# A change to a kernel

A Trainium2 kernel in Tile for eight cores. Each change is traced through the code before it is run; then its result is given, and at the end why.

## The inputs

From the reference program:

~~~python
kernel_name = 'mk_sandwich_d1_jaxref_r4_1c79d3'
~~~

The reference program's inputs, by name, type and shape, before any split over the cores:

~~~text
L0_attn_hidden_states: bfloat16 [4, 1024, 256]
L0_attn_Wq: bfloat16 [256, 256]
L0_attn_Wk: bfloat16 [256, 256]
L0_attn_fc1_w: bfloat16 [16, 1]
L0_attn_fc1_b: bfloat16 [16]
L0_attn_fc2_w: bfloat16 [256, 16]
L0_attn_fc2_b: bfloat16 [256]
L0_ffn_gate_w: bfloat16 [256, 8]
L0_ffn_gate_b: bfloat16 [8]
L0_ffn_w1: bfloat16 [8, 256, 1024]
L0_ffn_b1: bfloat16 [8, 1024]
L0_ffn_w2: bfloat16 [8, 1024, 256]
L0_ffn_b2: bfloat16 [8, 256]
~~~

## The kernel

This version passes the check below.

~~~python
import numpy as np
import ml_dtypes
import concourse.bass as bass
from concourse import mybir
from concourse.libnrt import (
    TRN2_NUM_CORES_PER_NODE,
    PhysicalAddress,
    get_dma_mask_from_physical,
    logical_to_physical_core_id,
)
from concourse.kernels.custom_comms.operand import DstId, remote_transfer
F32 = mybir.dt.float32
F16 = mybir.dt.float16
I32 = mybir.dt.int32
BF = mybir.dt.bfloat16
U32 = mybir.dt.uint32
AF = mybir.ActivationFunctionType
OP = mybir.AluOpType
EPS = 1e-5
NEG = -1e30
def input_shard_spec():
    return {"L0_attn_hidden_states": (("core_a", "core_b"), None, None)}
def _plan(node):
    phys = [logical_to_physical_core_id(lg, node, trn_type="TRN2") for lg in range(TRN2_NUM_CORES_PER_NODE)]
    plan = {}
    for lg, ps in enumerate(phys):
        chip = phys[lg - lg % 8 : lg - lg % 8 + 8]
        masks = [get_dma_mask_from_physical(p, chip[0]) for p in chip]
        plan[ps] = (lg % 8, chip[0], masks[lg % 8], sum(bin(m).count("1") for m in masks))
    return plan
def _tables():
    d = 256
    inv = (np.float32(32.0) ** (-np.arange(0, d, 2, dtype=np.float32) / np.float32(d))).astype(np.float32)
    pos = np.arange(1024, dtype=np.float32)
    ang = (inv[:, None] * pos[None, :]).astype(np.float32)
    return (
        np.cos(ang).astype(ml_dtypes.bfloat16),
        np.sin(ang).astype(ml_dtypes.bfloat16),
    )
def _consts():
    cos, sin = _tables()
    qi, oi, ki = np.meshgrid(np.arange(128), np.arange(2), np.arange(128), indexing="ij")
    order = np.arange(1024).reshape(4, 128, 2).transpose(0, 2, 1)
    rope = np.stack([t.astype(np.float32)[:, order] for t in (cos, sin)], axis=1)
    dyn = np.zeros((2, 128, 1280), np.float32)
    for c in range(2):
        dyn[c, :, 0:256] = np.where(2 * ki + oi <= 2 * qi + c, 0.0, NEG).reshape(128, 256)
        dyn[c, :, 256:1280] = rope[:, :, :, c].reshape(128, 1024)
    rope = np.ascontiguousarray(rope.reshape(128, 2048)).astype(ml_dtypes.bfloat16)
    dyn = dyn.astype(ml_dtypes.bfloat16)
    mats = np.zeros((128, 384), np.float32)
    mats[:, 0:128] = np.eye(128)
    mats[:, 128:256] = np.triu(np.ones((128, 128)), 1)
    mats[:, 256:384] = 1.0
    mats = mats.astype(ml_dtypes.bfloat16)
    iota = np.broadcast_to(np.arange(1, 513, dtype=np.float16)[None], (128, 512))
    io = np.zeros((128, 16), np.float32)
    io[:, 0:8] = np.arange(8)[None]
    io[:, 8:16] = np.arange(128)[:, None] + 128 * np.arange(8)[None]
    raw = np.concatenate([np.ascontiguousarray(iota).view(np.int16), io.view(np.int16)], axis=1)
    return dyn, rope, mats, np.ascontiguousarray(raw).view(ml_dtypes.bfloat16)
def kernel(tc, ins, outs):
    nc = tc.nc
    x = ins["L0_attn_hidden_states"]
    out = outs[0]
    wq, wk = ins["L0_attn_Wq"], ins["L0_attn_Wk"]
    fc1w, fc1b = ins["L0_attn_fc1_w"], ins["L0_attn_fc1_b"]
    fc2w, fc2b = ins["L0_attn_fc2_w"], ins["L0_attn_fc2_b"]
    gw, gb = ins["L0_ffn_gate_w"], ins["L0_ffn_gate_b"]
    w1, b1, w2, b2 = ins["L0_ffn_w1"], ins["L0_ffn_b1"], ins["L0_ffn_w2"], ins["L0_ffn_b2"]
    ET = mybir.EngineType
    dyn_np, rope_np, mats_np, raw_np = _consts()
    dyn_d = nc.inline_tensor(dyn_np, name="c_dyn")
    rope_d = nc.inline_tensor(rope_np, name="c_rope")
    mats_d = nc.inline_tensor(mats_np, name="c_mats")
    raw_d = nc.inline_tensor(raw_np, name="c_raw")
    import contextlib
    with contextlib.ExitStack() as es:
        P = es.enter_context(tc.sbuf_pool(name="pers", bufs=1))
        att = contextlib.ExitStack()
        W = att.enter_context(tc.sbuf_pool(name="work", bufs=2))
        def st(shape, dt, name):
            return P.tile(shape, dt, name=name)
        xa = [W.tile([128, 2, 2, 256], BF, name=f"x{h}", bufs=1) for h in range(2)]
        xv = x[0].rearrange("(i p o) d -> p i o d", o=2, p=128)
        for h in range(2):
            nc.sync.dma_start(out=xa[h][:], in_=xv[:, 2 * h : 2 * h + 2])
        def xtile(j):
            return xa[j // 4][:, (j % 4) // 2, j % 2]
        c = nc.sync.snap(nc.sync.partition_id() % 2)
        xo = st([128, 4, 256], BF, "xo")
        cst = st([128, 384], BF, "cst")
        nc.scalar.dma_start(out=cst[:], in_=mats_d[:, :])
        ident, UT, ONE = cst[:, 0:128], cst[:, 128:256], cst[:, 256:384]
        wqk = st([128, 2, 2, 256], BF, "wqk")
        nc.scalar.dma_start(out=wqk[:, 0], in_=wk[:, :].rearrange("(h p) d -> p h d", p=128))
        nc.scalar.dma_start(out=wqk[:, 1], in_=wq[:, :].rearrange("(h p) d -> p h d", p=128))
        cst2 = W.tile([128, 2048], BF, name="cst2", bufs=1)
        cs = cst2[:].rearrange("p (k j q) -> p k j q", k=2, q=128)
        rope_v = rope_d[:, :].rearrange("p (k j q) -> p k j q", k=2, q=128)
        nc.sync.dma_start(out=cs[:, :, 0:4], in_=rope_v[:, :, 0:4])
        dyn = st([128, 1280], BF, "dyn")
        nc.sync.dma_start(out=dyn[:], in_=dyn_d[:, :, :][bass.ds(c, 1)][0])
        nc.sync.dma_start(out=cs[:, :, 4:8], in_=rope_v[:, :, 4:8])
        maskt = dyn[:, 0:256]
        csq = dyn[:, 256:1280].rearrange("p (k i q) -> p k i q", k=2, q=128)
        nc.sync.dma_start(
            out=xo[:], in_=x[0].rearrange("(i p o) d -> o p i d", o=2, p=128)[bass.ds(c, 1)][0]
        )
        fw = st([128, 2, 113], BF, "fw")
        nc.gpsimd.memset(fw[:], 0.0)
        fws = st([128, 2, 17], BF, "fws")
        nc.gpsimd.dma_start(out=fws[:, :, 0:16], in_=fc2w[:, :].rearrange("(h p) k -> p h k", p=128))
        nc.gpsimd.dma_start(out=fws[:, :, 16:17], in_=fc2b[:].rearrange("(h p k) -> p h k", p=128, k=1))
        gwt = st([128, 2, 8], BF, "gwt")
        nc.gpsimd.dma_start(out=gwt[:], in_=gw[:, :].rearrange("(h p) e -> p h e", p=128))
        f1 = st([128, 2, 16], BF, "f1")
        nc.gpsimd.dma_start(out=f1[:, 0], in_=fc1w[:, :].rearrange("a b -> b a").partition_broadcast(128))
        nc.gpsimd.dma_start(out=f1[:, 1], in_=fc1b[:].partition_broadcast(128))
        gbt = st([128, 8], BF, "gbt")
        nc.gpsimd.dma_start(out=gbt[:], in_=gb[:].partition_broadcast(128))
        b1r = st([80, 128], BF, "b1r")
        nc.gpsimd.dma_start(out=b1r[0:64], in_=b1[:, :].rearrange("e (f p) -> (e f) p", p=128))
        nc.gpsimd.dma_start(out=b1r[64:80], in_=b2[:, :].rearrange("e (h p) -> (e h) p", p=128))
        w1t = [st([128, 2, 1024], BF, f"w1t{e}") for e in range(8)]
        w2t = [st([128, 8, 256], BF, f"w2t{e}") for e in range(8)]
        raw = st([128, 544], BF, "raw")
        for e in range(8):
            nc.sync.dma_start(out=w1t[e][:], in_=w1[e].rearrange("(h p) f -> p h f", p=128))
            nc.sync.dma_start(out=w2t[e][:], in_=w2[e].rearrange("(f p) d -> p f d", p=128))
            if e == 0:
                nc.sync.dma_start(out=raw[:], in_=raw_d[:, :])
        iota = raw[:, 0:512].bitcast(F16)
        iot = raw[:, 512:544].bitcast(F32)
        io8 = iot[:, 0:8]
        zz = st([128, 512], BF, "zz")
        nc.vector.memset(zz[:], 0.0)
        mhalf = st([128, 8], F32, "mhalf")
        nc.gpsimd.memset(mhalf[:], -0.5)
        H = [st([128, 113], BF, f"H{i}") for i in range(4)]
        for i in range(4):
            nc.vector.memset(H[i][:], 0.0)
            nc.vector.memset(H[i][:, 64:65], 1.0)
            nc.vector.memset(H[i][:, 112:113], 1.0)
        Fm = st([113, 264], BF, "Fm")
        nc.vector.memset(Fm[:], 0.0)
        onesf = st([128, 8], F32, "onesf")
        nc.vector.memset(onesf[:], 1.0)
        epst = st([128, 1], F32, "epst")
        nc.vector.memset(epst[:], EPS)
        every = [st([128, 8, 256], BF, f"every{i}") for i in range(4)]
        yT = st([128, 2, 1536], BF, "yT")
        yes = [st([128, 2, 512], BF, f"ye{k}") for k in range(2)]
        nc.vector.memset(yes[0][:], 0.0)
        nc.vector.memset(yes[1][:], 0.0)
        def rstd(out_ap, var_ap, n, name, pool):
            t = pool.tile([128, n], F32, name=name + "ln", bufs=4)
            nc.scalar.activation(out=t[:], in_=var_ap, func=AF.Ln, bias=epst[:, 0:1])
            nc.scalar.activation(out=out_ap, in_=t[:], func=AF.Exp, scale=-0.5)
        def junk(n, cols=512):
            for _ in range(n):
                nc.tensor.matmul(jk[:, 0:cols], zz[:, 0:128], zz[:, 0:cols], start=True, stop=True)
        xnT = [st([128, 2, 512], BF, f"xnT{g}") for g in range(2)]
        wT = [st([128, 2, 256], BF, f"wT{k}") for k in range(2)]
        kT = [st([128, 2, 512], BF, f"kT{g}") for g in range(2)]
        qT = [st([128, 2, 256], BF, f"qT{g}") for g in range(2)]
        xoT = [st([128, 2, 256], BF, f"xoT{p}") for p in range(2)]
        rawx = st([128, 4, 8], F32, "rawx")
        nG = st([128, 8], F32, "nG")
        oacc = [st([128, 1], F32, f"oacc{i}") for i in range(4)]
        x1 = [st([128, 256], F32, f"x1{i}") for i in range(4)]
        hib = st([128, 4, 256], BF, "hib")
        c2 = st([128, 4], F32, "c2")
        lg = [st([128, 8], F32, f"lg{i}") for i in range(4)]
        mx = st([128, 4, 8], F32, "mx")
        mi = st([128, 4, 8], U32, "mi")
        b1c = st([128, 80], F32, "b1c")
        b2c = b1c[:, 64:80]
        with tc.psum_pool(name="psA", bufs=2) as PS, tc.manual_schedule(
            engines={ET.PE, ET.Activation, ET.DVE, ET.Pool}
        ):
            nc.scalar.preload_act_table_set("natural_log_exp_and_others")
            cP = nc.tensor.snap(nc.tensor.partition_id() % 2)
            jk = PS.tile([128, 512], F32, name="jk", tag="sc")
            junk(8)
            def wload(k):
                pt = PS.tile([128, 2, 256], BF, name="pt", tag="tp")
                for dh in range(2):
                    for ih in range(2):
                        nc.tensor.transpose(
                            pt[:, ih, dh * 128 : (dh + 1) * 128],
                            wqk[:, k, dh, ih * 128 : (ih + 1) * 128],
                            ident,
                        )
                nc.scalar.copy(out=wT[k][:], in_=pt[:])
            mvs, rs = {}, {}
            def ln1_stats(p):
                mv = W.tile([128, 2, 2], F32, name="l1mv", bufs=4)
                s6 = W.tile([128, 2, 6], F32, name="l1s6", bufs=4)
                for t in range(2):
                    nc.vector.bn_stats(out=s6[:, t], in_=xtile(2 * p + t))
                for t in range(2):
                    nc.vector.bn_aggr(out=mv[:, t], in_=s6[:, t])
                r = W.tile([128, 2], F32, name="l1r", bufs=4)
                rstd(r[:], mv[:, :, 1], 2, "l1", W)
                mvs[p], rs[p] = mv, r
            def ln1_apply(p):
                mv, r = mvs[p], rs[p]
                pt = PS.tile([128, 2, 256], BF, name="ptx", tag="tp")
                for t in range(2):
                    xn = W.tile([128, 256], BF, name="xn", bufs=4)
                    nc.vector.tensor_scalar(
                        out=xn[:], in0=xtile(2 * p + t), scalar1=mv[:, t, 0:1], scalar2=r[:, t : t + 1],
                        op0=OP.subtract, op1=OP.mult,
                    )
                    for h in range(2):
                        nc.tensor.transpose(
                            pt[:, h, t * 128 : (t + 1) * 128], xn[:, h * 128 : (h + 1) * 128], ident
                        )
                nc.scalar.copy(out=xnT[p // 2][:, :, (p % 2) * 256 : (p % 2 + 1) * 256], in_=pt[:])
            kr, qr = {}, {}
            def kproj(g):
                kr[g] = W.tile([128, 2, 512], BF, name="kr")
                for dh in range(2):
                    pk = PS.tile([128, 512], F32, name="pk", tag="pj")
                    for ih in range(2):
                        nc.tensor.matmul(
                            pk[:], wT[0][:, ih, dh * 128 : (dh + 1) * 128], xnT[g][:, ih],
                            start=(ih == 0), stop=(ih == 1),
                        )
                    nc.scalar.copy(out=kr[g][:, dh], in_=pk[:])
            def qproj(g):
                qr[g] = W.tile([128, 2, 256], BF, name="qr")
                pk = PS.tile([128, 2, 256], F32, name="pk", tag="pj")
                for dh in range(2):
                    for ih in range(2):
                        own = xnT[g][:, ih].rearrange("p (i o q) -> p o i q", o=2, q=128)[:, bass.ds(cP, 1)][:, 0]
                        nc.tensor.matmul(
                            pk[:, dh], wT[1][:, ih, dh * 128 : (dh + 1) * 128], own,
                            start=(ih == 0), stop=(ih == 1),
                        )
                nc.scalar.copy(out=qr[g][:], in_=pk[:])
            def rope(dst, src, cosap, sinap, shape, eng=None):
                eng = eng or nc.vector
                a = W.tile([128] + shape, BF, name="ra", tag="ra%d" % len(shape))
                b = W.tile([128] + shape, BF, name="rb", tag="rb%d" % len(shape))
                eng.tensor_mul(out=a[:], in0=src, in1=cosap)
                eng.tensor_mul(out=b[:], in0=src, in1=sinap)
                eng.tensor_sub(out=dst[:, 0], in0=a[:, 0], in1=b[:, 1])
                eng.tensor_add(out=dst[:, 1], in0=a[:, 1], in1=b[:, 0])
            def krope(g):
                t = [
                    cs[:, k, 4 * g : 4 * g + 4, :].rearrange("p j q -> p (j q)").unsqueeze(1).to_broadcast([128, 2, 512])
                    for k in range(2)
                ]
                rope(kT[g][:], kr[g][:], t[0], t[1], [2, 512])
            def qrope(g, eng=None):
                t = [
                    csq[:, k, 2 * g : 2 * g + 2, :].unsqueeze(1).to_broadcast([128, 2, 2, 128])
                    for k in range(2)
                ]
                v = lambda ap: ap.rearrange("p h (i q) -> p h i q", q=128)
                rope(v(qT[g][:]), v(qr[g][:]), t[0], t[1], [2, 2, 128], eng)
            def rawT(p):
                px = PS.tile([128, 2, 256], BF, name="px", tag="pj")
                for t in range(2):
                    for h in range(2):
                        nc.tensor.transpose(
                            px[:, h, t * 128 : (t + 1) * 128], xo[:, 2 * p + t, h * 128 : (h + 1) * 128], ident
                        )
                nc.scalar.copy(out=xoT[p][:], in_=px[:])
            ln1_stats(0)
            ln1_stats(1)
            wload(0)
            junk(1)
            ln1_apply(0)
            junk(1)
            ln1_stats(2)
            ln1_apply(1)
            ln1_stats(3)
            wload(1)
            kproj(0)
            ln1_apply(2)
            qproj(0)
            ln1_apply(3)
            def score(i):
                nfull = 256 * i + 256
                ps = PS.tile([128, 1024], F32, name="ps", tag="sc")
                for b0 in range(0, nfull, 512):
                    n = min(512, nfull - b0)
                    last = b0 + n == nfull
                    for dh in range(2):
                        nc.tensor.matmul(
                            ps[:, b0 : b0 + n], qT[i // 2][:, dh, (i % 2) * 128 : (i % 2 + 1) * 128],
                            kT[b0 // 512][:, dh, 0:n], start=(dh == 0), stop=(dh == 1),
                        )
                        if last and dh == 0:
                            nc.tensor.matmul(
                                ps[:, 256 * i : 256 * i + 256], ident, maskt, start=False, stop=False,
                                skip_group_check=True,
                            )
                ex = W.tile([128, 1024], BF, name="ex")
                nc.scalar.activation(
                    out=ex[:, :nfull], in_=ps[:, :nfull], func=AF.Exp, scale=1.0 / 16, accum_out=oacc[i][:]
                )
            krope(0)
            kproj(1)
            qrope(0)
            qproj(1)
            krope(1)
            qrope(1)
            nc.gpsimd.tensor_copy(out=fw[:, :, 0:16], in_=fws[:, :, 0:16])
            nc.gpsimd.tensor_copy(out=fw[:, :, 32:48], in_=fws[:, :, 0:16])
            nc.gpsimd.tensor_copy(out=fw[:, :, 96:112], in_=fws[:, :, 0:16])
            nc.gpsimd.tensor_copy(out=fw[:, :, 64:65], in_=fws[:, :, 16:17])
            nc.gpsimd.tensor_copy(out=fw[:, :, 112:113], in_=fws[:, :, 16:17])
            for i in range(4):
                nc.gpsimd.memset(every[i][:].rearrange("p r d -> p (r d)").bitcast(F32), 0.0)
            pf = PS.tile([128, 384], BF, name="pf", tag="tp")
            for h in range(2):
                nc.tensor.transpose(pf[0:113, h * 128 : (h + 1) * 128], fw[:, h], ident)
            nc.tensor.transpose(pf[:, 256:336], b1r[:], cst[0:80, 0:80])
            nc.scalar.copy(out=Fm[0:65, 0:256], in_=pf[0:65, 0:256])
            nc.scalar.copy(out=b1c[:], in_=pf[:, 256:336])
            score(0)
            score(1)
            rawT(0)
            rawT(1)
            pg0 = PS.tile([128, 64], F32, name="pg0", tag="pj")
            for h in range(2):
                nc.tensor.matmul(pg0[0:113, 0:8], fw[:, h], gwt[:, h], start=(h == 0), stop=(h == 1))
            for h in range(2):
                nc.tensor.matmul(pg0[:, 8:16], ONE, gwt[:, h], start=(h == 0), stop=(h == 1))
            for i in range(4):
                for h in range(2):
                    nc.tensor.matmul(
                        pg0[:, 16 + 8 * i : 24 + 8 * i], xoT[i // 2][:, h, (i % 2) * 128 : (i % 2 + 1) * 128], gwt[:, h],
                        start=(h == 0), stop=(h == 1),
                    )
            nc.scalar.copy(out=Fm[0:65, 256:264], in_=pg0[0:65, 0:8])
            fhi = st([113, 8], BF, "fhi")
            nc.scalar.copy(out=fhi[96:113], in_=pg0[96:113, 0:8])
            nc.vector.tensor_sub(out=Fm[96:113, 256:264], in0=pg0[96:113, 0:8], in1=fhi[96:113])
            nc.scalar.activation(out=nG[:], in_=pg0[:, 8:16], func=AF.Copy, scale=-1.0)
            nc.scalar.copy(out=rawx[:].rearrange("p i e -> p (i e)"), in_=pg0[:, 16:48])
            py = {}
            r2, r3, mva, mvb, lx, ht, pht = {}, {}, {}, {}, {}, {}, {}
            def chain(i):
                def fc_a():
                    ht[i] = W.tile([128, 16], F32, name="ht", bufs=4)
                    nc.vector.scalar_tensor_tensor(
                        out=ht[i][:], in0=f1[:, 0], scalar=oacc[i][:, 0:1], in1=f1[:, 1], op0=OP.mult, op1=OP.add
                    )
                def fc_b():
                    nc.vector.tensor_scalar_max(
                        out=H[i][:, 0:112].rearrange("p (a k) -> p a k", k=16)[:, 0:7:6, :],
                        in0=ht[i][:].unsqueeze(1).to_broadcast([128, 2, 16]), scalar1=0.0,
                    )
                def fc_c():
                    nc.vector.scalar_tensor_tensor(
                        out=H[i][:, 32:48], in0=ht[i][:], scalar=0.0, in1=H[i][:, 0:16], op0=OP.max, op1=OP.subtract
                    )
                    ph = PS.tile([113, 128], BF, name="ph", tag="tp")
                    nc.tensor.transpose(ph[:], H[i][:], ident)
                    pht[i] = ph
                def fc_d():
                    HT = W.tile([113, 128], BF, name="HT")
                    nc.vector.tensor_copy(out=HT[:], in_=pht[i][:])
                    py[i] = PS.tile([128, 264], F32, name="py", tag="tp" if i == 2 else "pj")
                    nc.tensor.matmul(py[i][:], HT[:], Fm[:], start=True, stop=True)
                def y_stats():
                    s6 = W.tile([128, 6], F32, name="s6a", bufs=4)
                    mva[i] = s6, W.tile([128, 2], F32, name="mva", bufs=4)
                    nc.vector.bn_stats(out=s6[:], in_=py[i][:, 0:256])
                def y_aggr():
                    s6, mva[i] = mva[i]
                    nc.vector.bn_aggr(out=mva[i][:], in_=s6[:])
                def y_rstd():
                    ve = W.tile([128, 1], F32, name="ve2", bufs=4)
                    r2[i] = W.tile([128, 1], F32, name="r2", bufs=4)
                    nc.vector.tensor_scalar_add(out=ve[:], in0=mva[i][:, 1:2], scalar1=EPS)
                    nc.gpsimd.tensor_tensor(out=r2[i][:], in0=ve[:], in1=mhalf[:, 0:1], op=OP.pow)
                def x_make():
                    nc.vector.scalar_tensor_tensor(
                        out=x1[i][:], in0=py[i][:, 0:256], scalar=r2[i][:, 0:1], in1=xo[:, i],
                        op0=OP.mult, op1=OP.add,
                    )
                def l_make():
                    lx[i] = W.tile([128, 8], F32, name="lx", bufs=4)
                    nc.vector.scalar_tensor_tensor(
                        out=lx[i][:], in0=py[i][:, 256:264], scalar=r2[i][:, 0:1], in1=rawx[:, i],
                        op0=OP.mult, op1=OP.add,
                    )
                def x_stats():
                    s6 = W.tile([128, 6], F32, name="s6b", bufs=4)
                    mvb[i] = s6, W.tile([128, 2], F32, name="mvb", bufs=4)
                    nc.vector.bn_stats(out=s6[:], in_=x1[i][:])
                def x_aggr():
                    s6, mvb[i] = mvb[i]
                    nc.vector.bn_aggr(out=mvb[i][:], in_=s6[:])
                    r3[i] = W.tile([128, 1], F32, name="r3", bufs=4)
                    rstd(r3[i][:], mvb[i][:, 1:2], 1, "l3", W)
                def l_mean():
                    nc.vector.scalar_tensor_tensor(
                        out=lx[i][:], in0=nG[:], scalar=mvb[i][:, 0:1], in1=lx[i][:], op0=OP.mult, op1=OP.add
                    )
                def l_scale():
                    nc.vector.scalar_tensor_tensor(
                        out=lg[i][:], in0=lx[i][:], scalar=r3[i][:, 0:1], in1=gbt[:], op0=OP.mult, op1=OP.add
                    )
                def top_v():
                    nc.vector.max(out=mx[:, i], in_=lg[i][:])
                def top_i():
                    nc.vector.max_index(out=mi[:, i], in_max=mx[:, i], in_values=lg[i][:])
                return [
                    (0.15, 0.13, fc_a), (0.09, 0.13, fc_b), (0.09, 0.4, fc_c), (0.13, 0.45, fc_d),
                    (0.33, 0.13, y_stats), (0.08, 0.13, y_aggr), (0.07, 0.75, y_rstd),
                    (0.40, 0.0, x_make), (0.14, 0.0, l_make), (0.34, 0.13, x_stats),
                    (0.08, 0.13, x_aggr), (0.14, 0.5, l_mean), (0.14, 0.13, l_scale),
                    (0.08, 0.13, top_v), (0.08, 0.0, top_i),
                ]
            def finish(i):
                nm = W.tile([128, 1], F32, name="nm3", bufs=4)
                nc.gpsimd.tensor_scalar(
                    out=c2[:, i : i + 1], in0=mva[i][:, 0:1], scalar1=r2[i][:, 0:1], scalar2=-1.0,
                    op0=OP.mult, op1=OP.mult,
                )
                nc.gpsimd.tensor_scalar(
                    out=nm[:], in0=mvb[i][:, 0:1], scalar1=r3[i][:, 0:1], scalar2=-1.0, op0=OP.mult, op1=OP.mult
                )
                nc.scalar.activation(
                    out=hib[:, i], in_=x1[i][:], func=AF.Identity, scale=r3[i][:, 0:1], bias=nm[:, 0:1]
                )
            score(2)
            chains = [chain(i) for i in range(4)]
            ready = [0.0, 0.5, 1.9, 3.1]
            now = 0.0
            closed = 0
            steps = 0
            while any(chains):
                live = [i for i in range(4) if chains[i]]
                i = min(live, key=lambda k: (max(ready[k], now), k))
                cost, wait, step = chains[i].pop(0)
                now = max(ready[i], now) + cost
                ready[i] = now + wait
                step()
                steps += 1
                if steps == 6:
                    score(3)
                while closed < 4 and not chains[closed]:
                    finish(closed)
                    closed += 1
            jk = PS.tile([128, 512], F32, name="jk", tag="sc")
            junk(18)
        att.close()
        W = es.enter_context(tc.sbuf_pool(name="workB", bufs=2))
        with tc.psum_pool(name="psR", bufs=1) as PS, tc.manual_schedule(
            engines={ET.PE, ET.Activation, ET.DVE, ET.Pool}
        ):
            mif = st([128, 4, 2], F32, "mif")
            nc.vector.tensor_copy(out=mif[:], in_=mi[:, :, 0:2])
            oh = st([128, 2, 4, 8], F32, "oh")
            nc.vector.tensor_tensor(
                out=oh[:], in0=io8.unsqueeze(1).unsqueeze(1).to_broadcast([128, 2, 4, 8]),
                in1=mif[:].rearrange("p i k -> p k i").unsqueeze(3).to_broadcast([128, 2, 4, 8]), op=OP.is_equal,
            )
            mask = st([128, 4, 8], BF, "mask")
            nc.vector.tensor_add(out=mask[:], in0=oh[:, 0], in1=oh[:, 1])
            dd = st([128, 4], F32, "dd")
            nc.vector.tensor_sub(out=dd[:], in0=mx[:, :, 1], in1=mx[:, :, 0])
            ee = st([128, 4, 2], F32, "ee")
            nc.scalar.activation(out=ee[:, :, 1], in_=dd[:], func=AF.Exp)
            nc.scalar.preload_act_table_set("gelu_and_others")
            x1t = [st([128, 256], F32, f"x1t{i}") for i in range(4)]
            for i in range(4):
                nc.gpsimd.tensor_scalar_add(out=x1t[i][:], in0=x1[i][:], scalar1=c2[:, i : i + 1])
            wt = st([128, 4, 2], F32, "wt")
            r1 = st([128, 4, 8], F32, "r1")
            regs = st([1, 3, 8], I32, "regs")
            if True:
                jk = PS.tile([128, 512], F32, name="jk")
                ptot = PS.tile([128, 8], F32, name="ptot")
                for i in range(4):
                    nc.tensor.matmul(ptot[:], ONE, mask[:, i], start=(i == 0), stop=(i == 3))
                prk = PS.tile([128, 4, 8], F32, name="prk")
                for i in range(4):
                    for j in range(i + 1):
                        nc.tensor.matmul(
                            prk[:, i], UT if j == i else ONE, mask[:, j], start=(j == 0), stop=(j == i)
                        )
                junk(6)
                tot9 = st([128, 9], F32, "tot9")
                nc.vector.memset(tot9[:, 0:1], 0.0)
                tot = tot9[:, 1:9]
                nc.vector.tensor_copy(out=tot[:], in_=ptot[:])
                nc.vector.tensor_scalar_max(out=regs[:, 0], in0=tot[0:1], scalar1=1.0)
                rk = st([128, 4, 8], F32, "rk")
                nc.vector.tensor_copy(out=rk[:], in_=prk[:])
                nc.vector.scalar_tensor_tensor(
                    out=r1[:], in0=prk[:], scalar=1.0, in1=mask[:], op0=OP.add, op1=OP.mult
                )
                cum = st([128, 8], F32, "cum")
                nc.vector.tensor_tensor_scan(
                    out=cum[:], data0=onesf[:], data1=tot[:], initial=0.0, op0=OP.mult, op1=OP.add
                )
                fill = st([1, 8], F32, "fill")
                nc.vector.scalar_tensor_tensor(
                    out=fill[:], in0=tot9[0:1, 0:8], scalar=-256.0, in1=tot[0:1], op0=OP.add, op1=OP.add
                )
                nc.vector.tensor_scalar(
                    out=regs[:, 2], in0=fill[:], scalar1=-1.0, scalar2=1.0, op0=OP.mult, op1=OP.max
                )
                base = st([128, 8], F32, "base")
                nc.vector.tensor_sub(out=base[:], in0=cum[:], in1=tot[:])
                nc.vector.tensor_copy(out=regs[:, 1], in_=base[0:1])
            nc.vector.tensor_scalar_add(out=ee[:, :, 0], in0=ee[:, :, 1], scalar1=1.0)
            nc.vector.reciprocal(out=wt[:, :, 0], in_=ee[:, :, 0])
            nc.vector.tensor_mul(out=wt[:, :, 1], in0=wt[:, :, 0], in1=ee[:, :, 1])
        def load8(eng, which, lo, hi, why):
            _, vs = nc.values_load_multi_w_load_instructions(
                regs[0:1, which, :], engines=(eng,), min_val=lo, max_val=hi,
                skip_runtime_bounds_check_because=why,
            )
            return vs
        sh = {}
        for eng, et in ((nc.vector, ET.DVE), (nc.tensor, ET.PE), (nc.scalar, ET.Activation)):
            ns = load8(et, 0, 1, 512, "counts of 512 tokens, clamped to at least 1")
            srs = [eng.shape_register(e) for e in range(8)]
            for g in range(2):
                eng.move_shape(srs[4 * g : 4 * g + 4], [[(1, n)] for n in ns[4 * g : 4 * g + 4]])
            sh[et] = srs
        shV, shP, shA = sh[ET.DVE], sh[ET.PE], sh[ET.Activation]
        PT = st([128, 8, 512], BF, "PT")
        rows = st([128, 2, 512], F16, "rows")
        wrow = st([128, 2, 512], BF, "wrow")
        with tc.psum_pool(name="psB", bufs=2) as PS, tc.manual_schedule(
            engines={ET.PE, ET.Activation, ET.DVE}
        ):
            Pm, xg, hT, py, pg = {}, {}, {}, {}, {}
            def onehot(e):
                Pm[e] = W.tile([128, 4, 512], BF, name="Pm", bufs=3)
                for i in range(4):
                    nc.vector.tensor_scalar(
                        out=Pm[e][:, i].shape_from_register(shV[e]), in0=iota.shape_from_register(shV[e]),
                        scalar1=r1[:, i, e : e + 1], scalar2=None, op0=OP.is_equal,
                    )
            def gather(e, k):
                h, i = divmod(k, 4)
                if k == 0:
                    xg[e] = W.tile([128, 2, 512], BF, name="xg", bufs=2)
                if i == 0:
                    pg[e] = PS.tile([128, 512], F32, name="pg", tag="g", bufs=1)
                nc.tensor.matmul(
                    pg[e][:].shape_from_register(shP[e]), hib[:, i, h * 128 : (h + 1) * 128],
                    Pm[e][:, i].shape_from_register(shP[e]), start=(i == 0), stop=(i == 3),
                )
                if i == 3:
                    nc.vector.tensor_copy(
                        out=xg[e][:, h].shape_from_register(shV[e]), in_=pg[e][:].shape_from_register(shV[e])
                    )
            def ffn1(e, f):
                if f == 0:
                    hT[e] = W.tile([128, 8, 512], BF, name="hT", bufs=3)
                p = PS.tile([128, 512], F32, name="phh", tag="h", bufs=3)
                if e or f > 3:
                    nc.tensor.matmul(
                        p[:].shape_from_register(shJ[e]), zz[:, 0:128], zz[:].shape_from_register(shJ[e]),
                        start=True, stop=True,
                    )
                else:
                    nc.tensor.matmul(p[:, 0:384], zz[:, 0:128], zz[:, 0:384], start=True, stop=True)
                for h in range(2):
                    nc.tensor.matmul(
                        p[:].shape_from_register(shP[e]), w1t[e][:, h, f * 128 : (f + 1) * 128],
                        xg[e][:, h].shape_from_register(shP[e]), start=(h == 0), stop=(h == 1),
                    )
                nc.scalar.activation(
                    out=hT[e][:, f].shape_from_register(shA[e]), in_=p[:].shape_from_register(shA[e]),
                    func=AF.Gelu, bias=b1c[:, e * 8 + f : e * 8 + f + 1],
                )
            def ffn2(e, f):
                if f == 0:
                    py[e] = [PS.tile([128, 512], F32, name="pyy", tag="y", bufs=4) for _ in range(2)]
                for h in range(2):
                    nc.tensor.matmul(
                        py[e][h][:].shape_from_register(shP[e]), w2t[e][:, f, h * 128 : (h + 1) * 128],
                        hT[e][:, f].shape_from_register(shP[e]), start=(f == 0), stop=(f == 7),
                    )
            def store(e):
                ye = yes[e % 2]
                for h in range(2):
                    nc.vector.tensor_scalar_add(
                        out=ye[:, h].shape_from_register(shV[e]), in0=py[e][h][:].shape_from_register(shV[e]),
                        scalar1=b2c[:, e * 2 + h : e * 2 + h + 1],
                    )
                nc.vector.tensor_copy(out=yT[:, :, bass.ds(bases[e], 512)], in_=ye[:])
            ab = {}
            def scatter_eq(q):
                ab[q] = W.tile([128, 2, 512], BF, name="ab", bufs=8)
                nc.vector.tensor_scalar(
                    out=ab[q][:], in0=rows[:], scalar1=iot[:, 8 + q : 9 + q], scalar2=None, op0=OP.is_equal
                )
                nc.gpsimd.tensor_mul(out=ab[q][:], in0=ab[q][:], in1=wrow[:])
            def scatter_add(q):
                nc.vector.tensor_add(out=PT[:, q], in0=ab[q][:, 0], in1=ab[q][:, 1])
            onehot(0)
            onehot(1)
            for k in range(8):
                gather(0, k)
            sr = st([128, 4, 8], F32, "sr")
            nc.vector.tensor_add(out=sr[:], in0=rk[:], in1=base[:].unsqueeze(1).to_broadcast([128, 4, 8]))
            sk = st([128, 2, 4, 8], F32, "sk")
            nc.vector.tensor_mul(
                out=sk[:], in0=oh[:], in1=sr[:].unsqueeze(1).to_broadcast([128, 2, 4, 8])
            )
            s16 = st([128, 2, 4], F32, "s16")
            nc.vector.tensor_reduce(out=s16[:], in_=sk[:], axis=mybir.AxisListType.X, op=OP.add)
            s16h = st([128, 2, 4], F16, "s16h")
            nc.vector.tensor_copy(out=s16h[:], in_=s16[:])
            wth = st([128, 2, 4], BF, "wth")
            nc.vector.tensor_copy(out=wth[:], in_=wt[:].rearrange("p i k -> p k i"))
            bases = load8(ET.DVE, 1, 0, 1024, "a sum of counts of at most 1024 picks")
            shJ = [nc.tensor.shape_register(8 + e) for e in range(8)]
            def spread():
                p = PS.tile([128, 512], F32, name="phh", tag="h", bufs=3)
                for n, (src, dt, dst) in enumerate(((s16h, F16, rows), (wth, BF, wrow))):
                    nc.tensor.matmul(
                        p[0:8, n * 128 : (n + 1) * 128], src[:].rearrange("p k i -> p (k i)"), ident,
                        start=True, stop=True,
                    )
                    line = st([8, 128], dt, f"line{n}")
                    nc.vector.tensor_copy(out=line[:], in_=p[0:8, n * 128 : (n + 1) * 128])
                    d = nc.dram_tensor(f"line_d{n}", [8, 128], dt)
                    eng = nc.sync if n == 0 else nc.gpsimd
                    eng.dma_start(out=d[:, :], in_=line[:])
                    eng.dma_start(
                        out=dst[:].rearrange("p k t -> p (k t)"),
                        in_=d[:, :].rearrange("a b -> (a b)").partition_broadcast(128),
                    )
            jk = PS.tile([128, 512], F32, name="phh", tag="h", bufs=3)
            junk(1, 384)
            LAG = 8
            for t in range(64 + LAG):
                e, f = divmod(t, 8)
                if t == 4:
                    ns = load8(ET.PE, 2, 1, 256, "256 less two counts, clamped to at least 1")
                    for g in range(2):
                        nc.tensor.move_shape(shJ[4 * g : 4 * g + 4], [[(1, n)] for n in ns[4 * g : 4 * g + 4]])
                if t < 64:
                    ffn1(e, f)
                if t >= LAG:
                    ffn2(*divmod(t - LAG, 8))
                for k in ((0, 1), (2, 3), (), (4, 5), (6, 7), (), (), ())[f]:
                    if e + 1 < 8:
                        gather(e + 1, k)
                if f == 2 and 2 <= e < 8:
                    store(e - 2)
                if t == 3:
                    jk = PS.tile([128, 512], F32, name="phh", tag="h", bufs=3)
                    junk(2)
                    spread()
                if f == 1 and e == 0:
                    onehot(2)
                if f == 5 and e + 3 < 8:
                    onehot(e + 3)
                if f in (6, 7) and 1 <= e < 5:
                    scatter_eq(2 * e + f - 8)
                if f in (5, 6, 7) and 5 <= e < 8 and 3 * e + f - 20 < 8:
                    scatter_add(3 * e + f - 20)
                if t == 65:
                    store(6)
            store(7)
            jk = PS.tile([128, 512], F32, name="phh", tag="h", bufs=3)
            junk(8, 256)
        yq = w2t[0]
        fin = [st([128, 256], BF, f"fin{i}") for i in range(4)]
        with tc.psum_pool(name="psC", bufs=2) as PS, tc.manual_schedule(
            engines={ET.PE, ET.Activation, ET.DVE, ET.Pool}
        ):
            po = [PS.tile([128, 256], F32, name="po", bufs=4) for _ in range(4)]
            for q in range(8):
                pq = PS.tile([128, 256], BF, name="pq", bufs=4)
                for h in range(2):
                    nc.tensor.transpose(pq[:, h * 128 : (h + 1) * 128], yT[:, h, q * 128 : (q + 1) * 128], ident)
                if q % 2:
                    nc.scalar.copy(out=yq[:, q], in_=pq[:])
                else:
                    nc.vector.tensor_copy(out=yq[:, q], in_=pq[:])
            def combine(i):
                for q in range(8):
                    nc.tensor.matmul(
                        po[i][:], PT[:, q, i * 128 : (i + 1) * 128], yq[:, q], start=(q == 0), stop=(q == 7)
                    )
            def last(i):
                s6 = W.tile([128, 6], F32, name="s64", bufs=4)
                mv4 = W.tile([128, 2], F32, name="mv4", bufs=4)
                r4 = W.tile([128, 1], F32, name="r4", bufs=4)
                z = W.tile([128, 256], F32, name="z")
                nc.vector.bn_stats(out=s6[:], in_=po[i][:])
                nc.vector.bn_aggr(out=mv4[:], in_=s6[:])
                rstd(r4[:], mv4[:, 1:2], 1, "l4", W)
                nc.vector.tensor_scalar(
                    out=z[:], in0=po[i][:], scalar1=mv4[:, 0:1], scalar2=None, op0=OP.subtract
                )
                nc.vector.scalar_tensor_tensor(
                    out=fin[i][:], in0=z[:], scalar=r4[:, 0:1], in1=x1t[i][:], op0=OP.mult, op1=OP.add
                )
            nc.scalar.preload_act_table_set("natural_log_exp_and_others")
            for i in range(4):
                combine(i)
                last(i)
        ov = out[:, :, :].rearrange("b (i p o) d -> i p b (o d)", o=2, p=128)
        with tc.collective(
            replica_groups=[list(range(8))], shared_outs=[t[:] for t in every], sems=4
        ) as cc:
            for arm in tc.SwitchCoreId([ET.Pool], n=128 if _plan(0) == _plan(1) else 512):
                rank, to, mask, total = _plan(arm.node_id_4 & 1)[arm.pa.phys]
                pa = PhysicalAddress.from_phys(to)
                for i in range(4):
                    cc.remote_dma_fused(
                        [
                            remote_transfer(
                                dst_ids=[DstId(rid=pa.rid, pnc=pa.pnc)], dma_engine_mask=mask,
                                remote_sem=cc.sems[i].sem, src=fin[i][:], dst=every[i][:, rank],
                            )
                        ]
                    )
                if rank == 0:
                    for i in range(4):
                        cc.wait_inc(cc.sems[i], total, acquire=[every[i][:]])
            for i in range(4):
                ev = every[i][:].rearrange("p (b o) d -> p b (o d)", o=2)
                for h in range(2):
                    eng = nc.scalar if h and i > 1 else nc.sync
                    eng.dma_start(out=ov[i, :, 2 * h : 2 * h + 2], in_=ev[:, 2 * h : 2 * h + 2])
~~~

## The check

Each version is built for the chip and then run in the instruction-level simulator with its race detector on. The run must end, and the outputs must be finite and agree with the reference within bounds. A version can fail by a data race, a semaphore race, a deadlock, NaN or inf, wrong values, a read of memory that it has not written, or a refusal by the build. The simulator fills memory that was never written with NaN and refuses most reads of bytes that still belong to an earlier tile. Tile gives a tile its slot at its first write; tiles of one tag take their slots in the order in which the code first writes them, while other ready work may be reordered; a deadlock over slots is found when the kernel is built.

## Change 1, to the kernel above

~~~diff
--- before.py
+++ after.py
@@ -340,7 +340,6 @@
             nc.scalar.copy(out=Fm[0:65, 256:264], in_=pg0[0:65, 0:8])
             fhi = st([113, 8], BF, "fhi")
             nc.scalar.copy(out=fhi[96:113], in_=pg0[96:113, 0:8])
-            nc.vector.tensor_sub(out=Fm[96:113, 256:264], in0=pg0[96:113, 0:8], in1=fhi[96:113])
             nc.scalar.activation(out=nG[:], in_=pg0[:, 8:16], func=AF.Copy, scale=-1.0)
             nc.scalar.copy(out=rawx[:].rearrange("p i e -> p (i e)"), in_=pg0[:, 16:48])
             py = {}
@@ -413,43 +412,45 @@
                 def top_i():
                     nc.vector.max_index(out=mi[:, i], in_max=mx[:, i], in_values=lg[i][:])
                 return [
-                    (0.15, 0.13, fc_a), (0.09, 0.13, fc_b), (0.09, 0.4, fc_c), (0.13, 0.45, fc_d),
-                    (0.33, 0.13, y_stats), (0.08, 0.13, y_aggr), (0.07, 0.75, y_rstd),
-                    (0.40, 0.0, x_make), (0.14, 0.0, l_make), (0.34, 0.13, x_stats),
-                    (0.08, 0.13, x_aggr), (0.14, 0.5, l_mean), (0.14, 0.13, l_scale),
-                    (0.08, 0.13, top_v), (0.08, 0.0, top_i),
+                    (0.15, 0.13, fc_a), (0.09, 0.13, fc_b), (0.09, 0.47, fc_c), (0.13, 0.5, fc_d),
+                    (0.33, 0.13, y_stats), (0.08, 0.13, y_aggr), (0.07, 0.74, y_rstd),
+                    (0.40, 0.06, x_make), (0.34, 0.13, x_stats), (0.08, 0.13, x_aggr), (0.14, 0.0, l_make),
+                    (0.14, 0.3, l_mean), (0.14, 0.13, l_scale), (0.08, 0.13, top_v), (0.08, 0.0, top_i),
                 ]
             def finish(i):
                 nm = W.tile([128, 1], F32, name="nm3", bufs=4)
                 nc.gpsimd.tensor_scalar(
+                    out=nm[:], in0=mvb[i][:, 0:1], scalar1=r3[i][:, 0:1], scalar2=-1.0, op0=OP.mult, op1=OP.mult
+                )
+                nc.scalar.activation(
+                    out=hib[:, i], in_=x1[i][:], func=AF.Identity, scale=r3[i][:, 0:1], bias=nm[:, 0:1]
+                )
+            score(2)
+            chains = [chain(i) for i in range(4)]
+            for k in range(3):
+                for i in range(2):
+                    chains[i].pop(0)[2]()
+            score(3)
+            nc.vector.tensor_sub(out=Fm[96:113, 256:264], in0=pg0[96:113, 0:8], in1=fhi[96:113])
+            now, ready = 0.64, [0.9, 1.0, 1.4, 3.2]
+            while any(chains):
+                live = [i for i in range(4) if chains[i]]
+                now = max(now, min(ready[i] for i in live))
+                i = max((k for k in live if ready[k] <= now), key=lambda k: (sum(a + b for a, b, _ in chains[k]), -k))
+                cost, wait, step = chains[i].pop(0)
+                now += cost
+                ready[i] = now + wait
+                step()
+            for i in range(4):
+                finish(i)
+            x1t = [st([128, 256], F32, f"x1t{i}") for i in range(4)]
+            for i in range(4):
+                nc.gpsimd.tensor_scalar(
                     out=c2[:, i : i + 1], in0=mva[i][:, 0:1], scalar1=r2[i][:, 0:1], scalar2=-1.0,
                     op0=OP.mult, op1=OP.mult,
                 )
-                nc.gpsimd.tensor_scalar(
-                    out=nm[:], in0=mvb[i][:, 0:1], scalar1=r3[i][:, 0:1], scalar2=-1.0, op0=OP.mult, op1=OP.mult
-                )
-                nc.scalar.activation(
-                    out=hib[:, i], in_=x1[i][:], func=AF.Identity, scale=r3[i][:, 0:1], bias=nm[:, 0:1]
-                )
-            score(2)
-            chains = [chain(i) for i in range(4)]
-            ready = [0.0, 0.5, 1.9, 3.1]
-            now = 0.0
-            closed = 0
-            steps = 0
-            while any(chains):
-                live = [i for i in range(4) if chains[i]]
-                i = min(live, key=lambda k: (max(ready[k], now), k))
-                cost, wait, step = chains[i].pop(0)
-                now = max(ready[i], now) + cost
-                ready[i] = now + wait
-                step()
-                steps += 1
-                if steps == 6:
-                    score(3)
-                while closed < 4 and not chains[closed]:
-                    finish(closed)
-                    closed += 1
+            for i in range(4):
+                nc.gpsimd.tensor_scalar_add(out=x1t[i][:], in0=x1[i][:], scalar1=c2[:, i : i + 1])
             jk = PS.tile([128, 512], F32, name="jk", tag="sc")
             junk(18)
         att.close()
@@ -471,9 +472,6 @@
             ee = st([128, 4, 2], F32, "ee")
             nc.scalar.activation(out=ee[:, :, 1], in_=dd[:], func=AF.Exp)
             nc.scalar.preload_act_table_set("gelu_and_others")
-            x1t = [st([128, 256], F32, f"x1t{i}") for i in range(4)]
-            for i in range(4):
-                nc.gpsimd.tensor_scalar_add(out=x1t[i][:], in0=x1[i][:], scalar1=c2[:, i : i + 1])
             wt = st([128, 4, 2], F32, "wt")
             r1 = st([128, 4, 8], F32, "r1")
             regs = st([1, 3, 8], I32, "regs")
@@ -623,11 +621,12 @@
             shJ = [nc.tensor.shape_register(8 + e) for e in range(8)]
             def spread():
                 p = PS.tile([128, 512], F32, name="phh", tag="h", bufs=3)
-                for n, (src, dt, dst) in enumerate(((s16h, F16, rows), (wth, BF, wrow))):
+                for n, src in enumerate((s16h, wth)):
                     nc.tensor.matmul(
                         p[0:8, n * 128 : (n + 1) * 128], src[:].rearrange("p k i -> p (k i)"), ident,
                         start=True, stop=True,
                     )
+                for n, (dt, dst) in enumerate(((F16, rows), (BF, wrow))):
                     line = st([8, 128], dt, f"line{n}")
                     nc.vector.tensor_copy(out=line[:], in_=p[0:8, n * 128 : (n + 1) * 128])
                     d = nc.dram_tensor(f"line_d{n}", [8, 128], dt)
@@ -650,23 +649,24 @@
                     ffn1(e, f)
                 if t >= LAG:
                     ffn2(*divmod(t - LAG, 8))
-                for k in ((0, 1), (2, 3), (), (4, 5), (6, 7), (), (), ())[f]:
+                for k in ((0, 1), (2, 3), (), (), (4, 5), (6, 7), (), ())[f]:
                     if e + 1 < 8:
                         gather(e + 1, k)
                 if f == 2 and 2 <= e < 8:
                     store(e - 2)
-                if t == 3:
+                if t == 1:
                     jk = PS.tile([128, 512], F32, name="phh", tag="h", bufs=3)
                     junk(2)
+                if t == 2:
                     spread()
-                if f == 1 and e == 0:
+                if t == 3:
                     onehot(2)
                 if f == 5 and e + 3 < 8:
                     onehot(e + 3)
                 if f in (6, 7) and 1 <= e < 5:
                     scatter_eq(2 * e + f - 8)
-                if f in (5, 6, 7) and 5 <= e < 8 and 3 * e + f - 20 < 8:
-                    scatter_add(3 * e + f - 20)
+                if f in (6, 7) and 3 <= e < 7:
+                    scatter_add(2 * e + f - 12)
                 if t == 65:
                     store(6)
             store(7)
~~~

### Trace

1. The hunks, in order.
 - Hunk 1 removes `tensor_sub` into `Fm[96:113, 256:264]`, a reader of `pg0` (PSUM tag "pj").
 - Hunk 2 reorders the step list (`l_make` now follows `x_aggr`), changes waits, runs three steps of chains 0 and 1 first, then `score(3)`, then the `tensor_sub`, then a new picker that takes the longest remaining chain. `finish` runs after all chains; `c2` and `x1t` move into psA on Pool. PSUM tags "pj", "tp" and "sc" are touched.
 - Hunk 3 drops the old `x1t` block.
 - Hunk 4 splits the loop in `spread` (tag "h").
 - Hunk 5 moves gathers, `junk(2)`, `spread`, `onehot(2)` and `scatter_add`.

2. Is `Fm[96:113, 256:264]` written before its reader? The reader is `nc.tensor.matmul(py[i][:], HT[:], Fm[:], ...)` in `fc_d`. The three preliminary steps are `fc_a`, `fc_b` and `fc_c`, so every `fc_d` is traced after the moved `tensor_sub`. Tile then adds the dependency. `pg0` stays live longer, but `fc_a` to `fc_c` write nothing in "pj". Closed.

3. Slots in psA: `bufs=2`. A `ps` tile of 4 KiB takes two banks, so "sc" takes four banks, "tp" two and "pj" two, all eight. The last "pj" tiles in first-write order are px, px, `pg0`, py[0], py[1], py[3], because of `tag="tp" if i == 2 else "pj"`. The "tp" order depends on the picker. py[0] is read by `y_stats`, `x_make` and `l_make` (`in0=py[i][:, 256:264]`). Its slot is released only after `l_make(0)`, which now stands three steps after `x_make(0)`. Question: does DVE reach something that needs py[3] before `l_make(0)` and `l_make(1)`?

4. The picker by hand. Remaining cost plus wait is 5.45 for a full chain, and 4.39 from `fc_d`. It starts with `now, ready = 0.64, [0.9, 1.0, 1.4, 3.2]`.
 - 0.90 fc_d(0), 1.03 fc_d(1), 1.40 fc_a(2), 1.55 y_stats(0), 1.88 fc_b(2), 1.97 y_stats(1), 2.30 fc_c(2).
 - 2.39 y_aggr(0), 2.47 y_aggr(1), 2.60 y_rstd(0), 2.68 y_rstd(1), 2.86 fc_d(2), 3.20 fc_a(3).
 - 3.41 x_make(0), to 3.81. Then fc_b(3) to 3.90, y_stats(2) to 4.23, fc_c(3) to 4.32, x_make(1) to 4.72, y_aggr(2) to 4.80.
 - At 4.80 chain 3 is ready (4.79) with 4.39 remaining, above 1.82 for chains 0 and 1. fc_d(3) runs to 4.93; `ready[3]` = 5.43.
 - y_rstd(2) to 5.00, x_stats(0) to 5.34, x_stats(1) to 5.68.
 - At 5.68 chain 0 is ready (5.47) with 1.35 remaining, and chain 3 is ready with 3.76. The `max` takes chain 3: y_stats(3), before x_aggr(0) and so before l_make(0).

5. What this means in the slots. The `fc_d(3)` matmul on PE is the first write of py[3], tag "pj". At that point py[0] and py[1] hold both slots, since neither `l_make(0)` nor `l_make(1)` has been traced. PE must wait for one release. DVE copies `HT` for chain 3, passes y_rstd(2), x_stats(0) and x_stats(1), and then meets `nc.vector.bn_stats(out=s6[:], in_=py[3]...)`, which waits for that PE matmul. `l_make(0)` stands behind it on DVE. The cycle is: y_stats(3) waits for matmul py[3], which waits for the release of py[0] or py[1], which waits for `l_make`, which follows y_stats(3) on DVE.

6. Can DVE run `l_make(0)` first? The block is `tc.manual_schedule(engines={ET.PE, ET.Activation, ET.DVE, ET.Pool})`, whose body is left out. A hand-computed order of DVE steps suggests that the listed engines likely keep the traced order. If DVE could be reordered, `x_aggr(0)` and `l_make(0)` would be ready and the cycle would dissolve. The Trainium skill says in the PSUM material that ScalarE and VectorE queues are strict FIFO, so an instruction waiting at the head is not overtaken at run time.

7. Does a tie or rounding in step 4 alter this? The tie at 5.00 between chains 0 and 1 only swaps x_stats(0) and x_stats(1). At 4.93 `y_rstd(2)` is ready at exactly `now`, by the same addition of 0.13; if it lost, x_stats(0) would come first and chain 3 would still win once past 5.43, unless `x_aggr(0)` and `l_make(0)` both fitted before. In that case x_stats(0) ends at 5.27, y_rstd(2) outranks chain 1 and ends at 5.34, and x_stats(1) ends at 5.68, giving the same choice. The ordering stands.

8. Had the earlier list the same danger? There `l_make` directly followed `x_make` with a wait of 0.0, and the picker chose the earliest ready chain, so py[0]'s last read came soon after x_make(0). The new placement of `l_make` is the removed protection.

9. "tp" tiles: ph0, ph1, ph2, py[2], ph3. ph2 replaces ph0 after fc_d(0); py[2] replaces ph1 after fc_d(1); ph3 replaces ph2 after fc_d(2), traced at 2.86, before fc_c(3). No cycle there. "sc": `score(3)` takes the slot of score(1), released by its Exp. Closed.

10. `finish` reads `mvb`, `r3` and `x1`, all produced earlier; the `bufs=4` tiles are one per chain. `c2` is written before the `x1t` adds on Pool, SBUF only, and `x1t` comes from the persistent pool, so it survives `att.close()`. Closed.

11. `spread`: both matmuls write disjoint columns of one bank before the copies. The Trainium skill says in the PSUM material that `first_mm` clears bits and not data, so columns 0 to 127 survive the second start. `s16h` and `wth` are made before the loop. Closed.

12. The later loop: gather k=4..7 at f=4 and f=5 still ends before the next `ffn1` row. `onehot(2)` at t=3 precedes gather(2) at t=8. `scatter_eq(q)` runs at e=1+q//2 and `scatter_add(q)` at e=3+q//2, with q from 0 to 7 in both. Closed.

13. Weighing: the only fault found is the "pj" cycle of step 5. It is met while slots are assigned, at build time, before any value is produced. It rests on DVE keeping the traced order in the manual block. The forecast is a deadlock over the PSUM slots of py[3] against `l_make(0)` and `l_make(1)`.

Verdict before the run: it deadlocks (chance of passing: 6 in 100).

### Result

The version deadlocked.

~~~text
concourse.bass_interp.DeadlockException: Deadlock detected!
Tile py_532 (needed by I-533, InstMatmult from kernel.py::369) is waiting for a slot of tag 'pj' of pool 'psA' (bufs=2); all of that tag's slots are held by py_486, py_490.
If the tiles on a line above must be live at the same time, raise bufs= for their tag or give some of them another tag.
Core 0, ins I-546, InstBNStats from kernel.py::373 deadlocked waiting for instruction I-533, InstMatmult from kernel.py::369 to complete in instruction I-546
Core 0, ins I-547, InstTensorScalarPtr from kernel.py::383 deadlocked waiting for instruction I-546, InstBNStats from kernel.py::373 to start in instruction I-547
Core 0, ins I-548, InstBNStatsAggregate from kernel.py::376 deadlocked waiting for instruction I-546, InstBNStats from kernel.py::373 to complete in instruction I-548
Core 0, ins I-548, InstBNStatsAggregate from kernel.py::376 deadlocked waiting for instruction I-547, InstTensorScalarPtr from kernel.py::383 to start in instruction I-548
Core 0, ins I-551, InstBNStats from kernel.py::396 deadlocked waiting for instruction I-547, InstTensorScalarPtr from kernel.py::383 to complete in instruction I-551
Core 0, ins I-551, InstBNStats from kernel.py::396 deadlocked waiting for instruction I-548, InstBNStatsAggregate from kernel.py::376 to start in instruction I-551
Core 0, ins I-554, InstTensorScalarPtr from kernel.py::380 deadlocked waiting for instruction I-548, InstBNStatsAggregate from kernel.py::376 to complete in instruction I-554
Core 0, ins I-554, InstTensorScalarPtr from kernel.py::380 deadlocked waiting for instruction I-551, InstBNStats from kernel.py::396 to start in instruction I-554
Core 0, ins I-555, InstTensorTensor from kernel.py::381 deadlocked waiting for instruction I-554, InstTensorScalarPtr from kernel.py::380 to complete in instruction I-555
Core 0, ins I-556, InstBNStatsAggregate from kernels/kernel
~~~

## Trying a fix

Step 5 found it: py_532 is py[3], written by I-533; py_486 and py_490 are py[0] and py[1]; I-546 is y_stats(3). The message is cut. Tag "tp" supplies a slot, ph3's, freed by the `HT` copy before I-533, so the new step order stays.

~~~diff
--- before.py
+++ after.py
@@ -366,5 +366,5 @@
                     HT = W.tile([113, 128], BF, name="HT")
                     nc.vector.tensor_copy(out=HT[:], in_=pht[i][:])
-                    py[i] = PS.tile([128, 264], F32, name="py", tag="tp" if i == 2 else "pj")
+                    py[i] = PS.tile([128, 264], F32, name="py", tag="tp" if i >= 2 else "pj")
                     nc.tensor.matmul(py[i][:], HT[:], Fm[:], start=True, stop=True)
                 def y_stats():
~~~

The "tp" order becomes ph0, ph1, ph2, py[2], ph3, py[3]. py[2] follows ph1, ph3 follows ph2, and py[3] follows ph3 after its copy, without waiting for any `l_make`. Nothing later uses "tp" in psA, and a py tile fits one bank, so the total stays eight banks. The moved `spread`, gathers and `x1t` were not reached by the failed run; their order recounts cleanly, which leaves a small risk. Chance of passing: 90 in 100.

The patched version passed the check.

The run confirms that py[3] under "tp" closes the build's deadlock and that the whole version, moved `spread`, gathers and `x1t` included, passes together; no hunk was tested alone, and the patched version was not run on a chip. The patch cures the fault and keeps every line of the change; the tag line that it alters stood in the kernel before the change. py[3] waits only for a copy its own matmul already needs. Putting `l_make` back behind `x_make` is another, untested place.

## Why change 1 failed

Under `tc.manual_schedule` a listed engine keeps its traced order, as the message's "to start" waits show for DVE. So when every slot of a tag is held, the reads that free at least one of them must not stand behind an instruction that waits for the tag's next tile. Before the change, `l_make` directly behind `x_make` and the picker's choice of the earliest ready chain freed py[0] in time.

On a chip. The build stops while the instructions are being ordered, so no program exists and nothing reaches a chip.

The trace in hindsight. Steps 4 and 5 decided it; recounted, the times and remaining sums agree. Step 1 has a slip without effect: "`c2` and `x1t` move into psA on Pool"; `c2` was already written there by `nc.gpsimd.tensor_scalar` in `finish`, so only the `x1t` block moves in from the next block. Step 6 rested on the left-out body of `tc.manual_schedule`; "waiting for instruction I-546 ... to start in instruction I-547" settles that DVE kept the traced order. Step 8 names the old protection rightly. Steps 9 to 12 closed their doubts. The patched version keeps the lines of steps 10 to 12 and agrees; it only adds py[3] at the end of the "tp" list of step 9.

To carry over. When a change moves a PSUM tile's last read later, or reorders a manual schedule, list that tag's tiles against bufs= and check that no engine must wait for a new tile before it issues the reads that free the slot which that tile needs.
